# A change to a kernel

A Trainium2 kernel in raw Bass. Each change is traced through the code before it is run; then its result is given, and at the end why.

## The inputs

From the reference program:

~~~python
kernel_name = 'mk_decoder_preln_d1_seqx_r4_2eb16f'
~~~

The reference program's inputs, by name, type and shape:

~~~text
x: float32 [4, 512, 1024]
ctx_1024: float32 [4, 64, 256]
mask_SxS2_ff0: float32 [512, 64]
L0_attn_Wq: float32 [1024, 1024]
L0_attn_bq: float32 [1024]
L0_attn_Wk: float32 [512, 1024]
L0_attn_bk: float32 [512]
L0_attn_Wv: float32 [512, 1024]
L0_attn_bv: float32 [512]
L0_ffn_gate_q: int32 [3584, 1024]
L0_ffn_gate_absmax: float32 [57344]
L0_ffn_up_q: int32 [3584, 1024]
L0_ffn_up_absmax: float32 [57344]
L0_ffn_down_q: int32 [1024, 3584]
L0_ffn_down_absmax: float32 [57344]
~~~

## The kernel

This version passes the check below. Parts that the changes do not touch are left out, as marked.

~~~python
import math
import numpy as np
import concourse.bass as bass
from concourse import mybir
from collections import namedtuple
from contextlib import ExitStack
FP32 = mybir.dt.float32
FP16 = mybir.dt.float16
BF16 = mybir.dt.bfloat16
INT32 = mybir.dt.int32
ALU = mybir.AluOpType
ACT = mybir.ActivationFunctionType
AX_X = mybir.AxisListType.X
B, T, C = 4, 512, 1024
# ... lines 15 to 17 left out
P = 128
CT = C // P
QT = T // P
RT = B * QT
# ... lines 22 to 24 left out
MC = M // P
GROUPS = MC // 2
HALF = 512
EPS = 1e-5
W_SCALE = 256.0
F_SCALE = 512.0
H_SCALE = 16.0
# ... lines 32 to 47 left out
class Memory:
    def __init__(self, nc, ctx):
        def sb(name, shape, dt):
            return ctx.enter_context(nc.sbuf_tensor(name, shape, dt))
# ... lines 52 to 76 left out
        self.w_h = sb("w_h", [P, CT, 4 * HALF], FP16)
        self.w_l = sb("w_l", [P, CT, 4 * HALF], FP16)
# ... lines 79 to 85 left out
        self.vx_l = sb("vx_l", [P, KVX, 2 * (D + 1)], FP16)
        self.x_unit = sb("x_unit", [P, 2, QT, 2, P], FP32)
        self.x_row = sb("x_row", [P, 2, C], FP32)
        self.xT = sb("xT", [P, QT, 2, CT, P], FP16)
        self.x1T = sb("x1T", [P, 2, CT, P], FP16)
        self.xn = sb("xn", [P, 2, C], FP32)
# ... lines 92 to 94 left out
        self.q_rows = sb("q_rows", [P, 2, 2 * PAIRS, T], FP16)
        self.k_rows = sb("k_rows", [P, 2, PAIRS, T], FP16)
        self.ps = ctx.enter_context(nc.psum_tensor("ps", [P, 8, HALF], FP32))
        self.bank = [self.ps[:, i, :] for i in range(8)]
        units = [self.x_unit[:, n, :, :, :].rearrange("p q a r -> p (q a r)") for n in range(2)]
        self.last_row = [self.x_row[:, 0, :]] + units + [self.x_row[:, 1, :]]
        self.feed_homes(arena)
    def feed_homes(self, arena):
        def flat(buf, dims):
            return buf[:].rearrange(f"p {dims} -> p ({dims})")
        def pieces(buf, size):
            return [buf[:, at:at + size] for at in range(0, buf.shape[1], size)]
        KT = CT // 2
        w_h, w_l = flat(self.w_h, "c n"), flat(self.w_l, "c n")
        q_rows, k_rows = flat(self.q_rows, "b s t"), flat(self.k_rows, "b s t")
        x1T, xT = flat(self.x1T, "a c n"), flat(self.xT, "q a c n")
# ... lines 111 to 114 left out
        block = 2 * KT * HALF
# ... lines 116 to 120 left out
        last = arena[:, 3 * strip:4 * strip]
        self.c_first = last[:, 0:2 * HALF].rearrange("p (n t) -> p n t", n=2)
        self.copies = [x1T.bitcast(FP32).rearrange("p (n t) -> p n t", n=2),
                       last[:, 2 * HALF:4 * HALF].rearrange("p (n t) -> p n t", n=2),
                       self.last_row[0].rearrange("p (n t) -> p n t", n=2)]
        self.sums = [[self.proj32[:, n, :] for n in range(2)] + pieces(nat, HALF),
# ... lines 127 to 133 stand in the diff
        self.line_first, self.line = held + [p_l[1][:, 0:HALF]], held + [self.p32[:, 2, :]]
        self.quarter_first = pieces(p_h[0], HALF) + pieces(p_h[1], HALF)
        self.quarter = pieces(xT[:, block:2 * block].bitcast(FP32), HALF)
        self.w_sum_first, self.w_sum = pieces(p_l[0], HALF), [self.p32[:, n, :] for n in range(2)]
# ... lines 138 to 153 stand in the diff
    M1, M2, M3, M4, M5, M6, M7 = range(7)
    X_ORDER = (M2, M5, M1, M3, M7, M4, M6)
    CUT = (M2, M4, M1, M3, M6, M5, M7)
    CUT_AT = {m: n for n, m in enumerate(CUT)}
# ... lines 158 to 163 left out
    PRODUCTS = (M2, M1, M3, M6, M4, M5, M7)
    POS = {m: n for n, m in enumerate(PRODUCTS)}
    DRAWN = (2, 3, 0, 1, 4, 5, 6, 7)
    PS_LINE = 6
    def __init__(self, nc, ctx, t, dram):
        def sb(name, shape, dt):
            return ctx.enter_context(nc.sbuf_tensor(name, shape, dt))
        def sem(name):
            return ctx.enter_context(nc.semaphore(name))
        self.nc, self.t, self.dram = nc, t, dram
# ... lines 174 to 185 left out
        self.x_low = sem("fx_low")
# ... lines 187 to 190 left out
        self.scaled = sem("scaled")
        self.w_summed = sem("w_summed")
        self.w_high = sem("fw_high")
# ... lines 194 to 200 stand in the diff
        return self.t.last_row[j % 4] if which else self.t.xn[:, j % 2, :]
# ... lines 202 to 259 left out
        for dst, (which, half) in zip(self.turned_banks(j), (((0, 0), (1, 1)), ((1, 0), (0, 1)))[phase]):
# ... lines 261 to 272 left out
    def sum_turned(self, dve, j, n):
        first, second = [self.t.bank[at] for at in self.turned_banks(j)]
# ... lines 275 to 294 left out
    def x_cut_low(self, pool, j, n):
        m = self.X_ORDER[n]
        pool.wait_ge(self.x_high, 7 * j + n + 1)
        self.nc.gpsimd.tensor_tensor(self.x_part(j, m, 1), self.x_source(j, n), self.x_part(j, m, 0), ALU.subtract)\
            .then_inc(self.x_low, 1)
    def tile_at(self, t):
# ... lines 301 to 307 stand in the diff
        return (self.t.w_sum if k else self.t.w_sum_first)[self.SUM_SLOT[m]]
# ... lines 309 to 312 left out
    def load_tile(self, sp, t):
        chunk, kind, half = self.tile_at(t)
        cols = slice(HALF * half, HALF * half + HALF)
        if t == 0:
            sp.wait_ge(self.x_low, 7 * self.SET)
        if t >= 2:
            sp.wait_ge(self.lined, self.NL * (t - 1))
        sp.dma_start(self.t.codes[:, t % 2, :], self.dram["codes"][chunk, kind, :, cols])\
            .then_inc(self.codes_loaded[t % 2], 16)
        if t >= 2:
            sp.wait_ge(self.scaled, t - 1)
        for s in range(2):
            sp.dma_start(self.t.scales[P // 2 * s:P // 2 * (s + 1), t % 2, :],
                         self.dram["scales"][chunk, kind, s:s + 1, cols].broadcast_to([P // 2, HALF]))\
                .then_inc(self.scales_loaded[t % 2], 16)
    def draw(self, act, t, part):
        if part == 0:
            act.wait_ge(self.codes_loaded[t % 2], 16 * (t // 2 + 1))
        for m in self.DRAWN[4 * part:4 * part + 4]:
            side, n = m % 2, m // 2
            if t >= 1:
                act.wait_ge(self.lut, self.LUT * (t - 1) + (self.LUT, self.LUT - 1, 1, 2, 3, 4, 5, self.LUT)[m])
            slope, intercept = (UPPER_LINES, LOWER_LINES)[side][n]
            out = self.line(t, side, n) if n else self.maximum(side)
            if n == 0:
                op = self.nc.scalar.activation(out, self.t.codes[:, t % 2, :], ACT.Relu, scale=slope,
                                               bias=(self.t.above, self.t.below)[side])
            else:
                op = self.nc.scalar.activation(out, self.t.codes[:, t % 2, :], ACT.Copy, scale=slope, bias=intercept)
            op.then_inc(self.lined, 1)
    def greater(self, dve, t, ops):
        for n in ops:
# ... lines 345 to 348 left out
            held, other = self.maximum(side), self.line(t, side, n // 2 + 1)
            self.nc.vector.tensor_tensor(other if n == self.LUT - 2 else held, held, other, ALU.max).then_inc(self.lut, 1)
# ... lines 351 to 362 stand in the diff
        pool.wait_ge(self.scales_loaded[t % 2], 32 * (t // 2 + 1))
        pool.wait_ge(self.lut, self.LUT * (t + 1))
        self.nc.gpsimd.tensor_tensor(self.quarter(t), self.quarter(t), self.t.scales[:, t % 2, :], ALU.mult)\
            .then_inc(self.scaled, 1)
    def sum_w(self, pool, k, m):
        a, b, op = self.SUM_OF[m]
        pool.wait_ge(self.scaled, 4 * k + max(a, b) + 1)
        M1, M2, M5, M6, M7 = self.M1, self.M2, self.M5, self.M6, self.M7
        last = {M2: (k - 1, M7), M1: (k - 1, M5), M6: (k, M2), M5: (k, M1), M7: (k, M6)}[m]
        if last[0] >= 0:
            pool.wait_ge(self.w_low, 7 * last[0] + self.CUT_AT[last[1]] + 1)
        self.nc.gpsimd.tensor_tensor(self.w_sum(k, m), self.quarter(4 * k + a), self.quarter(4 * k + b), op)\
            .then_inc(self.w_summed, 1)
    def w_source(self, k, m):
        return self.quarter(4 * k + self.DIRECT[m]) if m in self.DIRECT else self.w_sum(k, m)
    def cut_high(self, act, k, m):
        if m in self.DIRECT:
            act.wait_ge(self.scaled, 4 * k + self.DIRECT[m] + 1)
# ... lines 381 to 392 stand in the diff
        return ctx.enter_context(nc.sbuf_tensor(name, shape, dt))
    def sem(name):
        return ctx.enter_context(nc.semaphore(name))
    x_unit = t.x_unit
    x_row = t.x_row
    xT = t.xT
    x1T = t.x1T
# ... lines 400 to 404 left out
    xn = t.xn
# ... lines 406 to 438 left out
    w_high = sem("w_high")
    w_low = sem("w_low")
# ... lines 441 to 491 left out
    x_low = sem("x_low")
# ... lines 493 to 503 left out
    M1, M2, M3, M4, M5, M6, M7 = range(7)
# ... lines 505 to 780 left out
        for kind in range(3):
# ... lines 782 to 922 left out
        def ln_turn(at, half, dst, free=()):
# ... lines 924 to 1579 left out
def feed_forward(nc, ctx, block, t, feed, rest, dram):
    def sem(name):
        return ctx.enter_context(nc.semaphore(name))
# ... lines 1583 to 1589 stand in the diff
    left_done = sem("left_done")
# ... lines 1591 to 1616 stand in the diff
    def c32(s, n):
# ... lines 1618 to 1678 stand in the diff
            feed.load_tile(sp, at)
        for k in range(NK):
# ... lines 1681 to 1763 stand in the diff
        x_lows(4, range(4))
# ... lines 1765 to 1770 left out
        x_lows(7, range(7))
# ... lines 1772 to 1783 stand in the diff
            k, nb = s // 2, s % 2
            pe.wait_ge(w_low, 7 * k + CUT_AT[m] + 1)
            if m == M4:
                pe.wait_ge(copied, 2 * s + 1)
# ... lines 1788 to 1796 left out
            for n in range(3 * KT):
                c = n // 3
                w, x = ((0, 0), (0, 1), (1, 0))[n % 3]
                mm = nc.tensor.matmul(out, t.fw[k % 2][m][:, w, P * c:P * c + P], feed.x_of(nb, m, x, c),
# ... lines 1801 to 1803 left out
        def product_set(s):
            if s == 1:
                pe.wait_ge(x_low, 56)
            if s >= 2:
                pe.wait_ge(right_done, s - 1)
            for m in PRODUCTS:
                multiply(s, m)
# ... lines 1811 to 1836 stand in the diff
        for n, m in enumerate(PRODUCTS):
            multiply(0, m)
            if n in (1, 3, 5):
# ... lines 1840 to 1861 stand in the diff
                pass
            elif (s - 1) // 2 % 2:
                act.wait_ge(h_done, h_tile((s - 1) // 4, (s - 1) % 2, (C11, C22)[n]) + 1)
# ... lines 1865 to 1887 stand in the diff
            tiles = tiles_of(k, nb)
            last = s - 1
            highs = boxed_after(s)
            feed.draw(act, tiles[0], 0)
            if s >= 1:
                copy(s, 0)
# ... lines 1894 to 1925 stand in the diff
        def copies(j):
            for n in range(2):
                feed.copy_turned(act, j, n)
        def highs(j, ns):
# ... lines 1930 to 1946 left out
        act.wait_ge(right_done, 1)
        act.wait_ge(x_low, 49)
        highs(7, range(7))
# ... lines 1950 to 1962 stand in the diff
            dve.wait_ge(product, 7 * s + POS[M3] + 1)
            dve.wait_ge(copied, 2 * s + 1)
            nc.vector.tensor_tensor(c32(s, 1), ps_bank(s, 2), c32(s, 1), ALU.subtract).then_inc(differed, 1)
        def times_gate(s, c, src):
            i, nb = s // 4, s % 2
            out = h32(nb, c)
            dve.wait_ge(silu_done, 8 * i + 4 * nb + {C21: 1, C12: 2, C22: 3, C11: 4}[c])
            nc.vector.scalar_tensor_tensor(out, src, H_SCALE / F_SCALE, out, ALU.mult, ALU.mult).then_inc(h_done, 1)
        def left(s):
            i, nb, up = s // 4, s % 2, s // 2 % 2
# ... lines 1973 to 1979 stand in the diff
            i, nb, up = s // 4, s % 2, s // 2 % 2
# ... lines 1981 to 1987 stand in the diff
            i, nb, up = s // 4, s % 2, s // 2 % 2
            dve.wait_ge(product, 7 * s + POS[(M4, M5)[n]] + 1)
# ... lines 1990 to 1997 left out
        def look_up(at):
            feed.greater(dve, at, range(LUT - 1))
            feed.subtract(dve, at)
        def finish(s):
            right(s)
# ... lines 2003 to 2018 stand in the diff
                    dve.wait_ge(left_done, s + 1)
# ... lines 2020 to 2041 stand in the diff
        sums(4)
# ... lines 2043 to 2053 left out
            right_sum(0, n)
        finish(0)
# ... lines 2056 to 2066 stand in the diff
        feed = Feed(nc, ctx, t, dram)
        block = ctx.enter_context(nc.Block())
        rest = attention(nc, ctx, block, t, feed, dram)
        feed_forward(nc, ctx, block, t, feed, rest, dram)
def kernel(x, ctx_1024, mask_SxS2_ff0, L0_attn_Wq, L0_attn_bq, L0_attn_Wk, L0_attn_bk, L0_attn_Wv, L0_attn_bv,
# ... lines 2072 to 2104 left out
    dram = {name: nc.dram_tensor("in_" + name, a.shape, mybir.dt.from_np(a.dtype), kind="ExternalInput").ap()
            for name, a in arrays.items()}
    dram["x1"] = nc.dram_tensor("x1", [B, T, C], FP32, kind="Internal").ap()
# ... lines 2108 to 2114 stand in the diff
    return result.results[0]["out"].reshape(B, T, C)
~~~

## The check

Each version is built for the chip and then run in the instruction-level simulator with its race detector on. The run must end, and the outputs must be finite and agree with the reference within bounds. A version can fail by a data race, a semaphore race, a deadlock, NaN or inf, wrong values, a read of memory that it has not written, or a refusal by the build. The simulator fills memory that was never written with NaN and refuses most reads of bytes that still belong to an earlier tile.

## Change 1, to the kernel above

~~~diff
--- before.py
+++ after.py
@@ -127,7 +127,11 @@
                      [last[:, HALF * n:HALF * n + HALF] for n in range(4, 7)],
                      [row[:, at:at + HALF] for row in self.last_row[1:3] for at in (0, HALF)] + [self.xn[:, 0, 0:HALF]]]
         units = pieces(q_rows, 2 * HALF) + pieces(k_rows, 2 * HALF) + pieces(x1T, 2 * HALF)
-        self.fw = [[at.rearrange("p (a n) -> p a n", a=2) for at in units[7 * n:7 * n + 7]] for n in range(2)]
+        late = pieces(w_h, 2 * HALF) + pieces(w_l[:, 0:3 * block], 2 * HALF)
+        early, late = [[at[7 * n:7 * n + 7] for n in range(len(at) // 7)] for at in (units, late)]
+        self.fw = [[at.rearrange("p (a n) -> p a n", a=2) for at in slot] for slot in early]
+        self.fd = [[at.rearrange("p (a n) -> p a n", a=2) for at in slot]
+                   for slot in (early[0], late[0], early[1], late[1], late[2], late[3])]
         self.codes = flat(self.proj32, "a t").bitcast(INT32).rearrange("p (a t) -> p a t", a=2)
         self.scales = nat[:, 0:2 * HALF].rearrange("p (a t) -> p a t", a=2)
         held = pieces(w_l[:, 3 * block:4 * block].bitcast(FP32), HALF) + [nat[:, 2 * HALF:3 * HALF]]
@@ -138,16 +142,23 @@
         self.c32 = self.x_row[:, 0, :].rearrange("p (n t) -> p n t", n=2)
         self.h32 = pieces(xT[:, 0:block].bitcast(FP32), HALF) + pieces(unit[0], HALF) + pieces(unit[1], HALF)
         self.h_box = flat(self.xn, "n c")[:, 0:3 * HALF].bitcast(FP16).rearrange("p (s q a n) -> p s q a n", s=3, q=4, a=2)
-        self.down = pieces(q_rows[:, 0:6 * C], 2 * C) + pieces(w_h, 2 * C) + pieces(w_l[:, 0:6 * C], 2 * C)
+        row = self.x_row[:, 1, :]
+        self.h_sum = [row[:, 0:HALF], row[:, HALF:2 * HALF], flat(self.xn, "n c")[:, 3 * HALF:4 * HALF]]
         size = 7 * 2 * P
-        self.h_rows = pieces(w_l[:, 6 * C:6 * C + 3 * size], size) + pieces(k_rows[:, 0:2 * size], size) \
-            + [x1T[:, 0:size], self.x_row[:, 1, :].bitcast(FP16)[:, 0:size]]
+        whole = [self.x_unit[:].rearrange("p n q a r -> p (n q a r)").bitcast(FP16), flat(self.xn, "n c").bitcast(FP16)]
+        vx_l = self.vx_l[:].rearrange("p g n -> p (g n)")
+        self.h_first = [w_l[:, 3 * block - 7 * 2 * HALF + size * n:3 * block - 7 * 2 * HALF + size * (n + 1)] for n in range(4)]
+        self.h_slots = [[at[:, size * n:size * (n + 1)]] for at in whole for n in range(2)] + [[row.bitcast(FP16)[:, 0:size]]]
+        self.h_slots += [[whole[0][:, 2 * size:4 * C], whole[1][:, 2 * size:4 * C], row.bitcast(FP16)[:, size:2 * C],
+                          vx_l[:, 0:4 * P]]]
         self.y = [arena[:, C * r:C * r + C] for r in range(14)] + [xT[:, 0:block].bitcast(FP32)[:, C * r:C * r + C]
                                                                     for r in range(2)]
 class Feed:
     KT = CT // 2
     NK = 2 * GROUPS
     WT = 4 * NK
+    SLABS = (2, 3, 3, 3, 3)
+    NALL = NK + GROUPS
     NL, LUT = 8, 7
     BOXES = 3
     SET = 4
@@ -194,7 +205,6 @@
         self.w_low = sem("fw_low")
         self.product = sem("product")
         self.right_done = sem("right_done")
-        self.d_low = sem("d_low")
     def row(self, j, which):
         if j < self.SET:
             return (self.t.row_a, self.t.row_b)[which]
@@ -301,7 +311,20 @@
         if t < self.WT:
             k, j = t // 4, t % 4
             return k // 2 * 2 + (1, 1, 0, 0)[j], k % 2, (0, 1, 0, 1)[j]
-        return (t - self.WT) // 2, 2, t % 2
+        i, j = (t - self.WT) // 4, t % 4
+        return 2 * i + (0, 1, 0, 1)[j], 2, (1, 1, 0, 0)[j]
+    def parts(self, k):
+        return self.t.fw[k % 2] if k < self.NK else self.t.fd[(k - self.NK) % 6]
+    def slab_of(self, i):
+        return [s for s, n in enumerate(self.SLABS) for _ in range(n)][i]
+    def parts_free(self, k, m):
+        i, sets = k - self.NK, 2 * self.NK
+        if i <= 0 or i == 2:
+            before = k - 3 if i == 2 else k - 2
+            return 7 * (2 * before + 1) + self.POS[m] + 1
+        if i < 5:
+            return 7 * (sets - 1)
+        return 7 * (sets + 2 * QT * (self.slab_of(max(i - 6, 0)) + 1))
     def quarter(self, t):
         return (self.t.quarter_first if t < 4 else self.t.quarter)[t % 4]
     def w_sum(self, k, m):
@@ -351,12 +374,10 @@
     def subtract(self, dve, t):
         dve.wait_ge(self.lut, self.LUT * t + self.LUT - 1)
         k, j = t // 4, t % 4
-        if 8 <= t < self.WT + 4:
+        if t >= 8:
             dve.wait_ge(self.w_summed, 5 * (k - 1) + (3, 5, 4, 5)[j])
             if j in (1, 2):
                 dve.wait_ge(self.w_low, 7 * (k - 1) + (None, 2, 4)[j])
-        elif t >= self.WT + 4:
-            dve.wait_ge(self.d_low, t - 4 - self.WT + 1)
         self.nc.vector.tensor_tensor(self.quarter(t), self.maximum(0), self.line(t, 1, 3), ALU.subtract)\
             .then_inc(self.lut, 1)
     def scale(self, pool, t):
@@ -381,12 +402,48 @@
         else:
             act.wait_ge(self.w_summed, 5 * k + self.SUM_AT[m] + 1)
         if k >= 2:
-            act.wait_ge(self.product, 7 * (2 * (k - 2) + 1) + self.POS[m] + 1)
-        self.nc.scalar.activation(self.t.fw[k % 2][m][:, 0, :], self.w_source(k, m), ACT.Copy).then_inc(self.w_high, 1)
+            act.wait_ge(self.product, self.parts_free(k, m))
+        self.nc.scalar.activation(self.parts(k)[m][:, 0, :], self.w_source(k, m), ACT.Copy).then_inc(self.w_high, 1)
     def cut_low(self, pool, k, m):
         pool.wait_ge(self.w_high, 7 * k + self.CUT_AT[m] + 1)
-        self.nc.gpsimd.tensor_tensor(self.t.fw[k % 2][m][:, 1, :], self.w_source(k, m), self.t.fw[k % 2][m][:, 0, :],
+        self.nc.gpsimd.tensor_tensor(self.parts(k)[m][:, 1, :], self.w_source(k, m), self.parts(k)[m][:, 0, :],
                                      ALU.subtract).then_inc(self.w_low, 1)
+    def draw_tile(self, act, t):
+        k, j = t // 4, t % 4
+        M1, M2, M3, M4, M5, M6, M7 = range(7)
+        after = {0: ((), ()), 1: ((), ()), 2: ((M2, M4), ()), 3: ((M1, M3), (M6, M5, M7))}[j]
+        if k == self.NK + 1 and j == 0:
+            after = ((), (M5, M7))
+        for part in range(2):
+            self.draw(act, t, part)
+            for m in after[part]:
+                self.cut_high(act, k if j else k - 1, m)
+    def weigh_tile(self, pool, t):
+        k, j = t // 4, t % 4
+        M1, M2, M3, M4, M5, M6, M7 = range(7)
+        if j == 0:
+            self.scale(pool, t)
+            if k == self.NK + 1:
+                self.cut_low(pool, k - 1, M5)
+                self.cut_low(pool, k - 1, M7)
+        if j == 1:
+            self.scale(pool, t)
+            self.sum_w(pool, k, M2)
+        if j == 2:
+            self.cut_low(pool, k, M2)
+            self.cut_low(pool, k, M4)
+            self.scale(pool, t)
+            self.sum_w(pool, k, M1)
+            self.sum_w(pool, k, M6)
+        if j == 3:
+            self.cut_low(pool, k, M1)
+            self.cut_low(pool, k, M3)
+            self.scale(pool, t)
+            self.sum_w(pool, k, M5)
+            self.cut_low(pool, k, M6)
+            self.sum_w(pool, k, M7)
+            self.cut_low(pool, k, M5)
+            self.cut_low(pool, k, M7)
 Rest = namedtuple("Rest", "banks_free arena_free scores_done scores_turned row_done")
 def attention(nc, ctx, block, t, feed, dram):
     def sb(name, shape, dt):
@@ -1583,7 +1640,8 @@
     KT, NK, WT, LUT, BOXES = feed.KT, feed.NK, feed.WT, feed.LUT, feed.BOXES
     M1, M2, M3, M4, M5, M6, M7 = range(7)
     PRODUCTS, POS, CUT_AT = feed.PRODUCTS, feed.POS, feed.CUT_AT
-    product, right_done, d_low, w_low, x_low = feed.product, feed.right_done, feed.d_low, feed.w_low, feed.x_low
+    product, right_done, w_low, x_low = feed.product, feed.right_done, feed.w_low, feed.x_low
+    SLABS = feed.SLABS
     copied = sem("copied")
     differed = sem("differed")
     joined = sem("joined")
@@ -1591,26 +1649,36 @@
     right_summed = sem("right_summed")
     silu_done = sem("silu_done")
     h_done = sem("h_done")
+    h_summed = sem("h_summed")
     h_high = sem("h_high")
     h_low = sem("h_low")
     box_stored = [sem(f"box_stored{i}") for i in range(BOXES)]
-    d_high = sem("d_high")
     y_loaded = [sem(f"y_loaded{i}") for i in range(RT)]
-    h_loaded = [sem(f"h_loaded{i}") for i in range(7)]
-    down_done = sem("down_done")
+    first_loaded = [sem(f"first_loaded{i}") for i in range(2)]
+    h_loaded = [sem(f"h_loaded{i}") for i in range(2)]
     y_added = sem("y_added")
+    y11_added = sem("y11_added")
+    y22_added = sem("y22_added")
     out_stored = sem("out_stored")
     NSET = 2 * NK
     PS_OF = {M1: 0, M2: 1, M3: 2, M6: 3, M4: 1, M5: 2, M7: 0}
     C11, C12, C21, C22 = range(4)
     H_ORDER = (C22, C21, C12, C11)
     H_AT = {c: n for n, c in enumerate(H_ORDER)}
-    SLABS = (3, 4, 7, 7, 7)
+    ROWS = 2 * QT
     SLAB_AT = [sum(SLABS[:s]) for s in range(len(SLABS) + 1)]
-    NI = RT * len(SLABS)
-    D_SLOTS = 14
-    H_SLOTS = 7
-    LAST_TILE = WT + 2 * MC
+    ND = ROWS * len(SLABS)
+    LAST_TILE = 4 * feed.NALL
+    DOWN_SCALE = 1.0 / (H_SCALE * F_SCALE)
+    BOX = (M5, M7, M3, M2, M1, M4, M6)
+    BOX_AT = {m: n for n, m in enumerate(BOX)}
+    NBOX = 7 * NK
+    PLAIN = {M5: C22, M2: C11}
+    H_SUMS = (M7, M3, M1, M4, M6)
+    H_SUM_AT = {m: n for n, m in enumerate(H_SUMS)}
+    H_SUM_OF = {M7: (C21, C22, ALU.add), M3: (C12, C22, ALU.subtract), M1: (C11, C22, ALU.add),
+                M4: (C21, C11, ALU.subtract), M6: (C11, C12, ALU.add)}
+    BOXES_OF = {C22: 5, C21: 6, C12: 7, C11: 7}
     ps, h_box, y = t.ps, t.h_box, t.y
     def ps_bank(s, n):
         return ps[:, n + 4 * (s % 2) if n < 2 else n, :]
@@ -1618,61 +1686,108 @@
         return t.c32[:, n, :] if s else t.c_first[:, n, :]
     def h32(nb, c):
         return t.h32[4 * nb + c]
-    def down_weights(chunk):
-        return t.down[chunk % D_SLOTS].rearrange("p (a n) -> p a n", a=2)
-    def h_rows(slot):
-        return t.h_rows[slot].rearrange("p (c a n) -> p c a n", a=2, n=P)
     def tiles_of(k, nb):
-        if k + 1 < NK:
-            return [4 * (k + 1) + 2 * nb, 4 * (k + 1) + 2 * nb + 1]
-        return [WT + 3 * nb + n for n in range(3)]
-    def tiles_in(idx):
-        s, r = idx // RT, idx % RT
-        if s + 1 >= len(SLABS):
+        return [4 * (k + 1) + 2 * nb, 4 * (k + 1) + 2 * nb + 1]
+    FIRST = range(4 * (NK + 1), 4 * (NK + SLABS[0]))
+    def tiles_in(n):
+        slab, r = n // ROWS, n % ROWS
+        if slab + 1 >= len(SLABS):
             return []
-        lo, hi = 2 * SLAB_AT[s + 1], 2 * SLAB_AT[s + 2]
-        return [WT + lo + n for n in range((hi - lo) * r // RT, (hi - lo) * (r + 1) // RT)]
+        at, count = 4 * (NK + SLAB_AT[slab + 1]), 4 * SLABS[slab + 1]
+        return list(range(at + min(count, count * r // (ROWS - 1)), at + min(count, count * (r + 1) // (ROWS - 1))))
     def h_tile(i, nb, c):
         return 8 * i + 4 * nb + H_AT[c]
-    def h_at(n):
-        i, nb, c = n // 8, n // 4 % 2, H_ORDER[n % 4]
-        return 2 * i + (c in (C21, C22)), 2 * nb + (c in (C12, C22)), h32(nb, c)
+    def boxes_of(i, nb):
+        return [7 * (2 * i + nb) + n for n in range(7)]
+    def boxed_after(s):
+        last = s - 1
+        return boxes_of(last // 4, last % 2) if last >= 0 and last // 2 % 2 else []
+    def h_sum_index(b):
+        return 5 * (b // 7) + H_SUM_AT[BOX[b % 7]]
+    def box_source(b):
+        m, nb = BOX[b % 7], b // 7 % 2
+        return h32(nb, PLAIN[m]) if m in PLAIN else t.h_sum[h_sum_index(b) % 3]
+    def boxed(i, nb, c):
+        return 7 * (2 * i + nb) + BOXES_OF[c]
     def tiles_boxed(slot, before):
         return len(range(slot, before, BOXES))
-    def boxed_after(s):
-        last = s - 1
-        return [h_tile(last // 4, last % 2, c) for c in H_ORDER] if last >= 0 and last // 2 % 2 else []
+    def h_pieces(n, at):
+        slab, r = n // ROWS, n % ROWS
+        if slab == 0:
+            return [(t.h_first[2 * (r % 2) + at], 0, 7)]
+        out, first = [], 0
+        for piece in t.h_slots[3 * (r % 2) + at]:
+            count = piece.shape[1] // (2 * P)
+            out.append((piece, first, count))
+            first += count
+        return out
+    def h_part(n, at, m, half):
+        for piece, first, count in h_pieces(n, at):
+            if first <= BOX_AT[m] < first + count:
+                col = 2 * P * (BOX_AT[m] - first) + P * half
+                return piece[:, col:col + P]
+    def h_ready(n):
+        slab, r = n // ROWS, n % ROWS
+        if slab == 0:
+            return first_loaded[r % 2], 16 * SLABS[0] * (r // 2 + 1)
+        count = sum(len(t.h_slots[3 * (r % 2) + at]) for at in range(3))
+        return h_loaded[r % 2], 16 * count * (ROWS // 2 * (slab - 1) + r // 2 + 1)
+    def y_row(n, odd):
+        r = n % ROWS
+        return r // QT * 2 * QT + QT * odd + r % QT
+    def y_part(n, c):
+        row = y[y_row(n, c in (C12, C22))]
+        return row[:, 0:HALF] if c in (C11, C12) else row[:, HALF:2 * HALF]
     @block.sync
     def _(sp):
-        def store_h(n):
-            chunk, b, _ = h_at(n)
-            sp.wait_ge(h_low, n + 1)
-            sp.dma_start(dram["h"][QT * b:QT * b + QT, :, chunk, :].rearrange("q p n -> p q n"),
-                         h_box[:, n % BOXES, :, :, :].rearrange("p q a n -> p q (a n)"))\
-                .then_inc(box_stored[n % BOXES], 16)
-        def load_h(idx):
-            s, r = idx // RT, idx % RT
-            if idx == 0:
+        def store_h(b):
+            i, nb, at = b // 14, b // 7 % 2, b % 7
+            sp.wait_ge(h_low, b + 1)
+            sp.dma_start(dram["h"][QT * nb:QT * nb + QT, :, i, 2 * P * at:2 * P * at + 2 * P].rearrange("q p n -> p q n"),
+                         h_box[:, b % BOXES, :, :, :].rearrange("p q a n -> p q (a n)"))\
+                .then_inc(box_stored[b % BOXES], 16)
+        def load_h(n):
+            slab, r = n // ROWS, n % ROWS
+            if n == 0:
+                for slot in range(BOXES):
+                    sp.wait_ge(box_stored[slot], 16 * tiles_boxed(slot, 7 * 2 * SLABS[0]))
+            if n == ROWS:
+                for slot in range(BOXES):
+                    sp.wait_ge(box_stored[slot], 16 * tiles_boxed(slot, NBOX))
+            if n < 2:
                 sp.wait_ge(product, 7 * (NSET - 1))
-            if idx == 3:
-                sp.wait_ge(product, 7 * NSET)
-            if idx in (0, RT * (len(SLABS) - 1)):
-                for slot in range(BOXES):
-                    sp.wait_ge(box_stored[slot], 16 * tiles_boxed(slot, 8 * (GROUPS - 1) if idx == 0 else 8 * GROUPS))
-            if idx >= H_SLOTS:
-                sp.wait_ge(down_done, idx - H_SLOTS + 1)
-            sp.dma_start(h_rows(idx % H_SLOTS)[:, 0:SLABS[s], :, :].rearrange("p c a n -> p (c a n)"),
-                         dram["h"][r, :, SLAB_AT[s]:SLAB_AT[s + 1], :].rearrange("p c n -> p (c n)"))\
-                .then_inc(h_loaded[idx % H_SLOTS], 16)
+            elif n not in (ROWS, ROWS + 1):
+                sp.wait_ge(product, 7 * (NSET + n - 1))
+            for at in range(SLABS[slab]):
+                for piece, first, count in h_pieces(n, at):
+                    sp.dma_start(piece, dram["h"][r, :, SLAB_AT[slab] + at, 2 * P * first:2 * P * (first + count)])\
+                        .then_inc((h_loaded if slab else first_loaded)[r % 2], 16)
         def load_y(r):
             sp.dma_start(y[r], dram["x2"][r // QT, P * (r % QT):P * (r % QT) + P, :]).then_inc(y_loaded[r], 16)
+        def load_rows(n):
+            if n == 0:
+                sp.wait_ge(product, 7 * NSET)
+            if n == ROWS - 2:
+                sp.wait_ge(h_low, NBOX)
+            for odd in range(2):
+                load_y(y_row(n, odd))
+        def store_rows(n):
+            sp.wait_ge(y_added, 2 * (n + 1))
+            sp.wait_ge(y22_added, n + 1)
+            sp.wait_ge(right_done, NSET + n + 1)
+            for odd in range(2):
+                r = y_row(n, odd)
+                sp.dma_start(dram["out"][P * r:P * r + P, :], y[r]).then_inc(out_stored, 16)
         def half_step(k, nb):
             stores = boxed_after(2 * k + nb)
-            for n, at in enumerate(tiles_of(k, nb)):
-                for h in stores[2 * n:2 * n + 2]:
-                    store_h(h)
-                if at + 2 < LAST_TILE:
-                    feed.load_tile(sp, at + 2)
+            for h in stores[0:3]:
+                store_h(h)
+            feed.load_tile(sp, tiles_of(k, nb)[0] + 2)
+            for h in stores[3:5]:
+                store_h(h)
+            feed.load_tile(sp, tiles_of(k, nb)[1] + 2)
+            for h in stores[5:7]:
+                store_h(h)
         for j in range(6, 8):
             feed.load_pair(sp, j)
         for at in range(6, 8):
@@ -1681,83 +1796,87 @@
             for nb in range(2):
                 if (k, nb) != (0, 0):
                     half_step(k, nb)
-        for idx in range(3):
-            load_h(idx)
-        for h in range(8 * GROUPS - 4, 8 * GROUPS):
+        load_h(0)
+        load_h(1)
+        for at in FIRST[0:2]:
+            feed.load_tile(sp, at + 2)
+        load_rows(0)
+        for at in FIRST[2:4]:
+            feed.load_tile(sp, at + 2)
+        load_rows(1)
+        for h in boxes_of(GROUPS - 1, 1):
             store_h(h)
-        sp.wait_ge(product, 7 * NSET)
-        for r in range(4):
-            load_y(r)
-        for idx in range(3, H_SLOTS):
-            load_h(idx)
-        sp.wait_ge(h_low, 8 * GROUPS)
-        for r in range(4, RT):
-            load_y(r)
-        for idx in range(NI):
-            for at in tiles_in(idx):
+        for n in range(ND):
+            if 1 <= n < ND - 1:
+                load_h(n + 1)
+            if n + 2 < ROWS:
+                load_rows(n + 2)
+            for at in tiles_in(n):
                 if at + 2 < LAST_TILE:
                     feed.load_tile(sp, at + 2)
-            if idx >= NI - RT:
-                r = idx - NI + RT
-                sp.wait_ge(y_added, idx + 1)
-                sp.dma_start(dram["out"][P * r:P * r + P, :], y[r]).then_inc(out_stored, 16)
-            if idx >= 1 and idx + H_SLOTS - 1 < NI:
-                load_h(idx + H_SLOTS - 1)
+            if n - 1 >= ND - ROWS:
+                store_rows(n - 1)
+        store_rows(ND - 1)
         sp.wait_ge(out_stored, 16 * RT)
     @block.gpsimd
     def _(pool):
-        def down_low(at):
-            d = down_weights((at - WT) // 2)
-            cols = slice(HALF * (at % 2), HALF * (at % 2) + HALF)
-            pool.wait_ge(d_high, at - WT + 1)
-            nc.gpsimd.tensor_tensor(d[:, 1, cols], feed.quarter(at), d[:, 0, cols], ALU.subtract).then_inc(d_low, 1)
-        def hidden_low(n):
-            box = h_box[:, n % BOXES, :, :, :]
-            pool.wait_ge(h_high, n + 1)
-            nc.gpsimd.tensor_tensor(box[:, :, 1, :], h_at(n)[2].rearrange("p (q t) -> p q t", t=P), box[:, :, 0, :],
+        def hidden_low(b):
+            box = h_box[:, b % BOXES, :, :, :]
+            pool.wait_ge(h_high, b + 1)
+            nc.gpsimd.tensor_tensor(box[:, :, 1, :], box_source(b).rearrange("p (q t) -> p q t", t=P), box[:, :, 0, :],
                                     ALU.subtract).then_inc(h_low, 1)
         def join(s):
             pool.wait_ge(copied, 2 * s + 2)
             pool.wait_ge(differed, s + 1)
             nc.gpsimd.tensor_tensor(c32(s, 0), c32(s, 0), c32(s, 1), ALU.add).then_inc(joined, 1)
+        def add_22(n):
+            out = y_part(n, C22)
+            pool.wait_ge(left_done, NSET + n + 1)
+            pool.wait_ge(joined, NSET + n + 1)
+            nc.gpsimd.tensor_tensor(out, c32(NSET + n, 0), out, ALU.add).then_inc(y22_added, 1)
+        def add_11(n):
+            out = y_part(n, C11)
+            if n < ROWS:
+                pool.wait_ge(y_loaded[y_row(n, 0)], 16)
+            else:
+                pool.wait_ge(right_done, NSET + n - ROWS + 1)
+            pool.wait_ge(right_summed, 2 * (NSET + n) + 2)
+            nc.gpsimd.tensor_tensor(out, c32(NSET + n, 1), out, ALU.add).then_inc(y11_added, 1)
         def half_step(k, nb):
             s = 2 * k + nb
             tiles = tiles_of(k, nb)
             lows = boxed_after(s)
-            for n in lows[0:2]:
-                hidden_low(n)
-            if nb == 1 and k + 1 < NK:
+            for b in lows[0:3]:
+                hidden_low(b)
+            if nb == 1:
                 feed.cut_low(pool, k + 1, M2)
                 feed.cut_low(pool, k + 1, M4)
             feed.scale(pool, tiles[0])
             if nb == 0 and k >= 1:
                 feed.cut_low(pool, k, M5)
                 feed.cut_low(pool, k, M7)
-            if nb == 1 and k + 1 < NK:
+            if nb == 1:
                 feed.sum_w(pool, k + 1, M1)
             if s >= 1:
                 join(s)
-            if nb == 1 and k + 1 < NK:
+            if nb == 1:
                 feed.sum_w(pool, k + 1, M6)
-            for n in lows[2:4]:
-                hidden_low(n)
-            if nb == 1 and k + 1 < NK:
+            for b in lows[3:5]:
+                hidden_low(b)
+            if nb == 1:
                 feed.cut_low(pool, k + 1, M1)
                 feed.cut_low(pool, k + 1, M3)
             feed.scale(pool, tiles[1])
-            if nb == 0 and k + 1 < NK:
+            for b in lows[5:7]:
+                hidden_low(b)
+            if nb == 0:
                 if k == 0:
                     rest.scores_turned(pool)
                 feed.sum_w(pool, k + 1, M2)
-            if nb == 1 and k + 1 < NK:
+            if nb == 1:
                 feed.sum_w(pool, k + 1, M5)
                 feed.cut_low(pool, k + 1, M6)
                 feed.sum_w(pool, k + 1, M7)
-            if k + 1 == NK:
-                down_low(tiles[0])
-                feed.scale(pool, tiles[2])
-                down_low(tiles[1])
-                down_low(tiles[2])
         def x_lows(j, ns):
             for n in ns:
                 feed.x_cut_low(pool, j, n)
@@ -1772,12 +1891,22 @@
         for k in range(NK):
             for nb in range(2):
                 half_step(k, nb)
-        for n in range(8 * GROUPS - 4, 8 * GROUPS):
-            hidden_low(n)
-        for idx in range(NI):
-            for at in tiles_in(idx):
-                feed.scale(pool, at)
-                down_low(at)
+        lows = boxes_of(GROUPS - 1, 1)
+        for n, at in enumerate(FIRST):
+            feed.weigh_tile(pool, at)
+            for b in lows[2 * n:2 * n + 2]:
+                hidden_low(b)
+        for n in range(ND):
+            tiles = tiles_in(n)
+            if n >= 1:
+                add_11(n - 1)
+            for at in tiles[0:1]:
+                feed.weigh_tile(pool, at)
+            join(NSET + n)
+            add_22(n)
+            for at in tiles[1:]:
+                feed.weigh_tile(pool, at)
+        add_11(ND - 1)
     @block.tensor
     def _(pe):
         def multiply(s, m):
@@ -1811,26 +1940,35 @@
         def turn(j):
             for phase in range(2):
                 feed.turn(pe, j, phase)
-        def down(idx):
-            s, r = idx // RT, idx % RT
-            if idx == 0:
-                pe.wait_ge(right_done, NSET - 1)
-            if idx == 1:
-                pe.wait_ge(right_done, NSET)
-            if idx >= 3:
-                pe.wait_ge(y_added, idx - 2)
-            pe.wait_ge(h_loaded[idx % H_SLOTS], 16 * (idx // H_SLOTS + 1))
-            hT = h_rows(idx % H_SLOTS)
-            for n, chunk in enumerate(range(SLAB_AT[s], SLAB_AT[s + 1])):
-                if r == 0:
-                    pe.wait_ge(d_low, 2 * chunk + 2)
-                d = down_weights(chunk)
-                for m, (h, w) in enumerate(((0, 0), (0, 1), (1, 0))):
-                    for half in range(2):
-                        mm = nc.tensor.matmul(ps[:, 2 * (idx % 3) + half, :], hT[:, n, h, :],
-                                              d[:, w, HALF * half:HALF * half + HALF],
-                                              start=(n == 0 and m == 0), stop=(n == SLABS[s] - 1 and m == 2))
-            mm.then_inc(down_done, 1)
+        def down_multiply(n, m):
+            slab, r = n // ROWS, n % ROWS
+            s, count = NSET + n, SLABS[slab]
+            if r == 0:
+                pe.wait_ge(w_low, 7 * (NK + SLAB_AT[slab + 1] - 1) + CUT_AT[m] + 1)
+            if m == M2:
+                pe.wait_ge(*h_ready(n))
+            if m == M4:
+                pe.wait_ge(copied, 2 * s + 1)
+            if m == M5:
+                pe.wait_ge(differed, s + 1)
+            if m == M7:
+                pe.wait_ge(copied, 2 * s + 2)
+            if m == M3:
+                pe.wait_ge(right_summed, 2 * s)
+            if m == M6:
+                pe.wait_ge(left_done, s)
+            out = ps_bank(s, PS_OF[m])
+            for c in range(count):
+                w = feed.parts(NK + SLAB_AT[slab] + c)[m]
+                for a, (h, half) in enumerate(((0, 0), (1, 0), (0, 1))):
+                    mm = nc.tensor.matmul(out, h_part(n, c, m, h), w[:, half, :],
+                                          start=(c == 0 and a == 0 and m in (M1, M2, M3, M6)),
+                                          stop=(c == count - 1 and a == 2), skip_group_check=m in (M4, M5, M7))
+            mm.then_inc(product, 1)
+        def down_set(n):
+            pe.wait_ge(right_done, NSET + n - 1)
+            for m in PRODUCTS:
+                down_multiply(n, m)
         rest.banks_free(pe)
         turn(4)
         pe.wait_ge(x_low, 28)
@@ -1840,22 +1978,10 @@
                 turn(5 + n // 2)
         for s in range(1, NSET):
             product_set(s)
-        for idx in range(NI):
-            down(idx)
+        for n in range(ND):
+            down_set(n)
     @block.scalar
     def _(act):
-        def down_high(at):
-            chunk = (at - WT) // 2
-            act.wait_ge(feed.scaled, at + 1)
-            if chunk < 3:
-                act.wait_ge(product, 7 * (NSET - 2))
-            elif chunk < D_SLOTS:
-                act.wait_ge(product, 7 * (NSET - 1))
-            else:
-                s = max(n for n in range(len(SLABS)) if SLAB_AT[n] <= chunk - D_SLOTS)
-                act.wait_ge(down_done, RT * (s + 1))
-            nc.scalar.activation(down_weights(chunk)[:, 0, HALF * (at % 2):HALF * (at % 2) + HALF],
-                                 feed.quarter(at), ACT.Copy).then_inc(d_high, 1)
         def copy(s, n):
             act.wait_ge(product, 7 * s + (POS[M2], POS[M1])[n] + 1)
             if s == 0:
@@ -1865,23 +1991,35 @@
             else:
                 act.wait_ge((right_done, left_done)[n], s)
             nc.scalar.activation(c32(s, 1 - n), ps_bank(s, 1 - n), ACT.Copy).then_inc(copied, 1)
+        def down_copy(n, at):
+            s = NSET + n
+            act.wait_ge(product, 7 * s + (POS[M2], POS[M1])[at] + 1)
+            if n == 0:
+                act.wait_ge(h_done, h_tile(GROUPS - 1, 1, (C11, C22)[at]) + 1)
+            else:
+                act.wait_ge((y11_added, y22_added)[at], n)
+            nc.scalar.activation(c32(s, 1 - at), ps_bank(s, 1 - at), ACT.Copy, scale=DOWN_SCALE).then_inc(copied, 1)
         def silu(s, c):
             i, nb = s // 4, s % 2
             out = h32(nb, c)
             if c in (C21, C12):
                 act.wait_ge(product, 7 * s + (POS[M4] if c == C21 else POS[M5]) + 1)
                 if i >= 1:
-                    act.wait_ge(h_low, h_tile(i - 1, nb, c) + 1)
+                    act.wait_ge(h_low, boxed(i - 1, nb, c))
                 src = ps_bank(s, 1 if c == C21 else 2)
             else:
                 act.wait_ge((left_done if c == C22 else right_done), s + 1)
                 src = out
             nc.scalar.activation(out, src, ACT.Silu, scale=1.0 / F_SCALE).then_inc(silu_done, 1)
-        def hidden_high(n):
-            act.wait_ge(h_done, n + 1)
-            if n >= BOXES:
-                act.wait_ge(box_stored[n % BOXES], 16 * (n // BOXES))
-            nc.scalar.activation(h_box[:, n % BOXES, :, 0, :], h_at(n)[2].rearrange("p (q t) -> p q t", t=P),
+        def hidden_high(b):
+            m, i, nb = BOX[b % 7], b // 14, b // 7 % 2
+            if m in PLAIN:
+                act.wait_ge(h_done, h_tile(i, nb, PLAIN[m]) + 1)
+            else:
+                act.wait_ge(h_summed, h_sum_index(b) + 1)
+            if b >= BOXES:
+                act.wait_ge(box_stored[b % BOXES], 16 * (b // BOXES))
+            nc.scalar.activation(h_box[:, b % BOXES, :, 0, :], box_source(b).rearrange("p (q t) -> p q t", t=P),
                                  ACT.Copy).then_inc(h_high, 1)
         def half_step(k, nb):
             s = 2 * k + nb
@@ -1894,32 +2032,28 @@
             if last >= 0 and last // 2 % 2 == 0:
                 silu(last, C22)
                 silu(last, C11)
-            for n in highs[0:2]:
-                hidden_high(n)
-            if nb == 1 and k + 1 < NK:
+            for b in highs[0:3]:
+                hidden_high(b)
+            if nb == 1:
                 feed.cut_high(act, k + 1, M2)
                 feed.cut_high(act, k + 1, M4)
             feed.draw(act, tiles[0], 1)
             if s >= 1:
                 copy(s, 1)
-            for n in highs[2:4]:
-                hidden_high(n)
+            for b in highs[3:5]:
+                hidden_high(b)
             if nb == 0 and k >= 1:
                 feed.cut_high(act, k, M5)
                 feed.cut_high(act, k, M7)
             feed.draw(act, tiles[1], 0)
-            if nb == 1 and k + 1 < NK:
+            if nb == 1:
                 feed.cut_high(act, k + 1, M1)
                 feed.cut_high(act, k + 1, M3)
             feed.draw(act, tiles[1], 1)
-            if nb == 1 and k + 1 < NK:
+            for b in highs[5:7]:
+                hidden_high(b)
+            if nb == 1:
                 feed.cut_high(act, k + 1, M6)
-            if k + 1 == NK:
-                down_high(tiles[0])
-                for part in range(2):
-                    feed.draw(act, tiles[2], part)
-                down_high(tiles[1])
-                down_high(tiles[2])
             if s >= 1 and k % 2 == 0:
                 silu(s, C21)
                 silu(s, C12)
@@ -1950,13 +2084,19 @@
         for k in range(NK):
             for nb in range(2):
                 half_step(k, nb)
-        for n in range(8 * GROUPS - 4, 8 * GROUPS):
-            hidden_high(n)
-        for idx in range(NI):
-            for at in tiles_in(idx):
-                feed.draw(act, at, 0)
-                feed.draw(act, at, 1)
-                down_high(at)
+        highs = boxes_of(GROUPS - 1, 1)
+        for n, at in enumerate(FIRST):
+            feed.draw_tile(act, at)
+            for b in highs[2 * n:2 * n + 2]:
+                hidden_high(b)
+        for n in range(ND):
+            tiles = tiles_in(n)
+            for at in tiles[0:1]:
+                feed.draw_tile(act, at)
+            down_copy(n, 0)
+            down_copy(n, 1)
+            for at in tiles[1:]:
+                feed.draw_tile(act, at)
     @block.vector
     def _(dve):
         def differ(s):
@@ -1973,7 +2113,7 @@
             dve.wait_ge(product, 7 * s + POS[M6] + 1)
             dve.wait_ge(joined, s + 1)
             if not up and i >= 1:
-                dve.wait_ge(h_low, h_tile(i - 1, nb, C22) + 1)
+                dve.wait_ge(h_low, boxed(i - 1, nb, C22))
             out = c32(s, 0) if up else h32(nb, C22)
             nc.vector.tensor_tensor(out, ps_bank(s, 3), c32(s, 0), ALU.add).then_inc(left_done, 1)
         def right(s):
@@ -1981,7 +2121,7 @@
             dve.wait_ge(product, 7 * s + POS[M7] + 1)
             dve.wait_ge(right_summed, 2 * s + 2)
             if not up and i >= 1:
-                dve.wait_ge(h_low, h_tile(i - 1, nb, C11) + 1)
+                dve.wait_ge(h_low, boxed(i - 1, nb, C11))
             out = c32(s, 1) if up else h32(nb, C11)
             nc.vector.tensor_tensor(out, ps_bank(s, 0), c32(s, 1), ALU.add).then_inc(right_done, 1)
         def right_sum(s, n):
@@ -2003,16 +2143,31 @@
             if s // 2 % 2:
                 dve.wait_ge(right_done, s + 1)
                 times_gate(s, C11, c32(s, 1))
+        def hidden_sum(b):
+            m, at, nb = BOX[b % 7], b // 7, b // 7 % 2
+            one, other, op = H_SUM_OF[m]
+            dve.wait_ge(h_done, 4 * at + max(H_AT[one], H_AT[other]) + 1)
+            g = h_sum_index(b)
+            if g >= 3:
+                dve.wait_ge(h_low, 7 * ((g - 3) // 5) + BOX_AT[H_SUMS[(g - 3) % 5]] + 1)
+            nc.vector.tensor_tensor(t.h_sum[g % 3], h32(nb, one), h32(nb, other), op).then_inc(h_summed, 1)
         def half_step(k, nb):
             s = 2 * k + nb
             up = k % 2
             tiles = tiles_of(k, nb)
+            boxes = boxed_after(s)
             if s >= 2:
                 finish(s - 1)
+            for b in boxes[1:3]:
+                hidden_sum(b)
             look_up(tiles[0])
+            for b in boxes[4:5]:
+                hidden_sum(b)
             if s >= 1:
                 differ(s)
             feed.greater(dve, tiles[1], range(3))
+            for b in boxes[5:6]:
+                hidden_sum(b)
             if s >= 1:
                 left(s)
                 if up:
@@ -2020,22 +2175,51 @@
                     times_gate(s, C22, c32(s, 0))
             feed.greater(dve, tiles[1], range(3, LUT - 1))
             feed.subtract(dve, tiles[1])
-            if k + 1 == NK:
-                look_up(tiles[2])
+            for b in boxes[6:7]:
+                hidden_sum(b)
             if s >= 1:
                 for n, c in enumerate((C21, C12)):
                     if up:
                         dve.wait_ge(product, 7 * s + POS[(M4, M5)[n]] + 1)
                         times_gate(s, c, ps_bank(s, 1 + n))
                     right_sum(s, n)
-        def add_down(idx):
-            r = idx % RT
-            if idx < RT:
-                dve.wait_ge(y_loaded[r], 16)
-            dve.wait_ge(down_done, idx + 1)
-            at = 2 * (idx % 3)
-            nc.vector.scalar_tensor_tensor(y[r], ps[:, at:at + 2, :].rearrange("p a n -> p (a n)"),
-                                           1.0 / (H_SCALE * F_SCALE), y[r], ALU.mult, ALU.add).then_inc(y_added, 1)
+        def down_differ(n):
+            s = NSET + n
+            dve.wait_ge(product, 7 * s + POS[M3] + 1)
+            dve.wait_ge(copied, 2 * s + 1)
+            nc.vector.scalar_tensor_tensor(c32(s, 1), ps_bank(s, 2), DOWN_SCALE, c32(s, 1), ALU.mult, ALU.subtract)\
+                .then_inc(differed, 1)
+        def y_ready(n, c):
+            if n < ROWS:
+                dve.wait_ge(y_loaded[y_row(n, c in (C12, C22))], 16)
+            elif c == C22:
+                dve.wait_ge(y22_added, n - ROWS + 1)
+            else:
+                dve.wait_ge(y_added, 2 * (n - ROWS) + (1 if c == C21 else 2))
+        def down_left(n):
+            s, out = NSET + n, y_part(n, C22)
+            dve.wait_ge(product, 7 * s + POS[M6] + 1)
+            y_ready(n, C22)
+            nc.vector.scalar_tensor_tensor(out, ps_bank(s, 3), DOWN_SCALE, out, ALU.mult, ALU.add).then_inc(left_done, 1)
+        def down_sums(n):
+            s = NSET + n
+            for at, c in enumerate((C21, C12)):
+                out = y_part(n, c)
+                dve.wait_ge(product, 7 * s + POS[(M4, M5)[at]] + 1)
+                y_ready(n, c)
+                nc.vector.scalar_tensor_tensor(out, ps_bank(s, 1 + at), DOWN_SCALE, out, ALU.mult, ALU.add)\
+                    .then_inc(y_added, 1)
+                if at == 0:
+                    dve.wait_ge(joined, s + 1)
+                else:
+                    dve.wait_ge(right_summed, 2 * s + 1)
+                nc.vector.scalar_tensor_tensor(c32(s, 1), ps_bank(s, 1 + at), (DOWN_SCALE, -DOWN_SCALE)[at], c32(s, 1),
+                                               ALU.mult, ALU.add).then_inc(right_summed, 1)
+        def down_right(n):
+            s, out = NSET + n, y_part(n, C11)
+            dve.wait_ge(product, 7 * s + POS[M7] + 1)
+            dve.wait_ge(y11_added, n + 1)
+            nc.vector.scalar_tensor_tensor(out, ps_bank(s, 0), DOWN_SCALE, out, ALU.mult, ALU.add).then_inc(right_done, 1)
         def sums(j):
             for n in range(5):
                 feed.sum_turned(dve, j, n)
@@ -2056,11 +2240,29 @@
         for k in range(NK):
             for nb in range(2):
                 half_step(k, nb)
+        boxes = boxes_of(GROUPS - 1, 1)
+        look_up(FIRST[0])
         finish(NSET - 1)
-        for idx in range(NI):
-            for at in tiles_in(idx):
+        look_up(FIRST[1])
+        for b in boxes[1:3]:
+            hidden_sum(b)
+        look_up(FIRST[2])
+        hidden_sum(boxes[4])
+        look_up(FIRST[3])
+        for b in boxes[5:7]:
+            hidden_sum(b)
+        for n in range(ND):
+            tiles = tiles_in(n)
+            if n >= 1:
+                down_right(n - 1)
+            for at in tiles[0:1]:
                 look_up(at)
-            add_down(idx)
+            down_differ(n)
+            down_left(n)
+            for at in tiles[1:]:
+                look_up(at)
+            down_sums(n)
+        down_right(ND - 1)
 def decoder_layer(nc, dram):
     with ExitStack() as ctx:
         t = Memory(nc, ctx)
@@ -2108,7 +2310,7 @@
     dram["x2"] = nc.dram_tensor("x2", [B, T, C], FP32, kind="Internal").ap()
     dram["xT"] = nc.dram_tensor("xT_parts", [2, QT, P, 2 * C], FP16, kind="Internal").ap()
     dram["nat"] = nc.dram_tensor("nat_parts", [2, 3, P, 2 * T], FP16, kind="Internal").ap()
-    dram["h"] = nc.dram_tensor("h_parts", [RT, P, MC, 2 * P], FP16, kind="Internal").ap()
+    dram["h"] = nc.dram_tensor("h_parts", [2 * QT, P, GROUPS, 7 * 2 * P], FP16, kind="Internal").ap()
     dram["out"] = nc.dram_tensor("out", [B * T, C], FP32, kind="ExternalOutput").ap()
     decoder_layer(nc, dram)
     result = run_bass_kernel_spmd(nc, [{"in_" + name: a for name, a in arrays.items()}], core_ids=[0])
~~~

### Trace

1. The hunks, in order.
   - Memory: `fw` is kept, and `fd` adds six slots of seven parts over `q_rows`, `k_rows`, `x1T`, `w_h` and `w_l`. `down` and `h_rows` go; `h_sum`, `h_first` and `h_slots` come, over `x_row`, `xn`, `x_unit`, `vx_l` and `w_l`.
   - Feed: `SLABS`, `NALL`, new `tile_at`, `parts`, `parts_free`, `draw_tile`, `weigh_tile`; `d_low` goes.
   - feed_forward names: `h_summed`, `first_loaded`, `h_loaded`, `y11_added`, `y22_added`, `BOX`, `H_SUMS`, and index helpers.
   - sync: box stores, `load_h`, `load_rows`, `store_rows`, tail order.
   - gpsimd: seven boxes per unit, `add_22`, `add_11`, tail.
   - tensor: `down_multiply`, seven products into the banks of `PS_OF`.
   - scalar: `down_copy`, `hidden_high` by box, tail.
   - vector: `hidden_sum`, `down_*`, tail.
   - DRAM `h` becomes `[2 * QT, P, GROUPS, 7 * 2 * P]`.

2. Sizes. The new `SLABS` sum to 14, and the old ones summed to 28 chunks, so GROUPS = 14, NK = 28, NSET = 56, WT = 112, LAST_TILE = 168, ROWS = 8, ND = 40, NBOX = 196. `late` has 16 pieces of `w_h` and 12 of `w_l[:, 0:12288]`, which is 28, four slots of seven. `early` is the 14 units as before. The shapes close.

3. Do `h_first` and `fd` overlap while both are live? `h_first` starts at 12288 - 7168 = 5120 and covers 4 * 1792 = 7168 elements, exactly `late[3]`, which is `fd[5]`. Its first user is i = 5, where `parts_free` gives 7 * (56 + 8), after all of slab 0. i = 0 reuses `early[0]` after sets 52 and 53; i = 2 reuses `early[1]` after set 55 (`before = k - 3` = 27). i = 6 and 7 wait for slab 0, i = 8 for slab 1. Closed. i = 1, 3 and 4 wait for 7 * 55; the removed `down_high` used the same count for `w_h` and `w_l`, and the owners of those bytes in set 55 are in lines left out.

4. Are the six `h_slots` complete? `x_unit` and `xn` give two runs of 1792 each with 512 left over; `x_row[:, 1]` gives 1792 and 256. The last slot is 512 + 512 + 256 + 512 = 1792, or 2 + 2 + 1 + 2 = 7 parts. The load of n = 8 waits for all 196 boxes stored, so `h32`, `h_sum` and `h_box` are done with. Closed.

5. Algebra. For down tiles `tile_at` gives (chunk, half) = (0, 1), (1, 1), (0, 0), (1, 0), which is A21, A22, A11, A12 with the output half first; up tiles give the same order. `H_SUM_OF` and `PLAIN` give the matching B operands: M1 takes C11 + C22, M3 takes C12 - C22, M7 takes C21 + C22. `y_part` puts C11 and C12 in the first columns, and `y_row` uses odd for C12 and C22. It agrees.

6. Does `h32` stay valid long enough? `BOXES_OF` is 5 for C22 (last read by M1, box 4), 6 for C21 (M4, box 5), 7 for C12 and C11 (M6, box 6). `hidden_sum` with g >= 3 waits for `h_low` of the box of g - 3. Closed.

7. Order inside a half step that has boxes. The scalar queue runs highs 0..2, 3..4, 5..6. Box 3 of a unit needs box 0 stored, and the sync half step begins `for h in stores[0:3]` before its first `load_tile`. Boxes 5 and 6 need boxes 2 and 3 stored; box 3 is stored after `load_tile(tiles[0] + 2)`, which needs tile `tiles[0]` drawn and scaled, and both come before highs 5..6. No cycle there.

8. The tail lacks that interleaving, so is it also free of a cycle? The last half step is s = 55, where `boxed_after(55)` is the unit of set 54, boxes 182..188. The last unit, `boxes_of(13, 1)`, is boxes 189..195, handled only after the loops. FIRST is tiles 116..119.

   Scalar queue: `feed.draw_tile(act, at)` followed by `for b in lows`-style slices `highs[2 * n:2 * n + 2]`:
   - draw 116, highs 189 and 190;
   - draw 117, highs 191 and 192;
   - draw 118, highs 193 and 194;
   - draw 119, high 195.

   Sync queue: `load_h(0)`, `load_h(1)`, tiles 118 and 119, `load_rows(0)`, tiles 120 and 121, `load_rows(1)`, and only then `for h in boxes_of(GROUPS - 1, 1): store_h(h)`.

9. The wait of `hidden_high(192)`: `act.wait_ge(box_stored[b % BOXES], 16 * (b // BOXES))` is `box_stored[0] >= 16 * 64` = 1024. Stores into slot 0 from earlier half steps are boxes 0, 3, ..., 186, which are 63 stores and 1008. The missing 16 can come only from the store of box 189, because 189 % 3 = 0 and `box_stored` has no other incrementing line than `store_h`.

10. Can sync reach the store of 189 first? Its load of tile 120 has `sp.wait_ge(self.lined, self.NL * (t - 1))` = 8 * 119 = 952. `draw` increments `lined` eight times a tile, so after tiles 0..117 it is 8 * 118 = 944. The next eight come from drawing tile 118, which the scalar queue reaches only after `hidden_high(192)`. So scalar waits for the store of 189, sync waits for tile 118 to be drawn, and each holds the other.

11. Could another route break the circle? The scalar queue is strict FIFO in the Trainium skill's account of engine queues, so tile 118's activations cannot pass a blocked instruction. Sync likewise executes its waits in program order. The loads before tile 120 can proceed: tiles 118 and 119 need only 116 and 117 drawn and scaled, and `load_rows(0)` needs product 392. Gpsimd can finish `hidden_low(189)` to 191, but that issues no store. Nothing depends on timing, on M's exact value, or on a left-out line.

12. The rest, briefly. In the down products `M4`, `M5` and `M7` wait for `copied`, `differed` and `copied` before continuing in banks 1, 2 and 0 (5, 2 and 4 in odd sets), and `M3` and `M6` wait for `right_summed` and `left_done`. `add_22` and `add_11` use only SBUF operands on gpsimd, so they are legal. `h_loaded` has no two rows of one parity in flight, since the load of n + 2 waits for set n. No earlier fault shows.

13. Weighing: step 10 is a closed cycle between the scalar and sync queues, met in the tail after set 55 and before any down output, on every schedule. The up sets before it show no failing line. The forecast is that the run stops with `box_stored[0]` at 1008 against 1024 and `lined` at 944 against 952.

Verdict before the run: it deadlocks (chance of passing: 3 in 100).

### Result

The version deadlocked.

~~~text
DeadlockException: Deadlock detected!
simulate(): machine quiescent with 8 timeline(s) still parked — deadlock:
  Core 0: ACT waits for DVE, DVE waits for ACT.
  Core 0: ACT is stuck at I-36121 (EventSemaphore, just before kernel.py:2022): h_summed (Sem212) is 135 and must be >= 136. DVE I-41535 (TensorTensor, kernel.py:2153) would add 1, but comes 13 instructions after I-41514, where DVE is stuck; 4 more instructions would add to it.
  Core 0: DVE is stuck at I-41514 (TensorTensor, kernel.py:373): lined (Sem118) is 936 and must be >= 939. ACT I-36125 (Activation, kernel.py:364) would add 1, but comes 3 instructions after I-36121, where ACT is stuck; 407 more instructions would add to it.
  Core 0: PE is stuck at I-29680 (EventSemaphore, just before kernel.py:1964): fw_low (Sem123) is 203 and must be >= 204. PL I-23269 (TensorTensor, kernel.py:409) would add 1, but comes 7 instructions after I-23257, where PL is stuck; 90 more instructions would add to it.
  Core 0: PL is stuck at I-23257 (TensorTensor, kernel.py:1826): h_high (Sem213) is 190 and must be >= 191. ACT I-36122 (Activation, kernel.py:2022) would add 1, but comes 1 instruction after I-36121, where ACT is stuck; 5 more instructions would add to it.
  Core 0: SP is stuck at I-20982 (DMACopy, kernel.py:343): lined (Sem118) is 936 and must be >= 944. ACT I-36125 (Activation, kernel.py:364) would add 1, but comes 3 instructions after I-36121, where ACT is stuck; 407 more instructions would add to it.
~~~

## Trying a fix

ACT stops in `hidden_high(190)`: box 190 is M7, sum index 135, so `h_summed` must reach 136. DVE runs `look_up(FIRST[1])`, tile 117, before `hidden_sum(190)` and needs `lined` 939; ACT has drawn tiles 0 to 116, 936, and draws 117 only after box 190. The change's vector tail set this off. `hidden_sum(boxes[5])`, 194, likewise follows `look_up(FIRST[3])`, yet ACT boxes 194 before drawing 119. SP's 944 is tile 119's load, a consequence. Step 10's cycle lies behind it: box 192 needs 189 stored, whereas SP first loads tile 120. The repair below forms 190 and 191 before tile 117's look-up and 194 before 119's, and stores 189 before tile 120's load. Reordering DVE and SP keeps ACT's and PL's matching two-box steps.

~~~diff
--- before.py
+++ after.py
@@ -1799,12 +1799,11 @@
         load_h(0)
         load_h(1)
-        for at in FIRST[0:2]:
+        stores = boxes_of(GROUPS - 1, 1)
+        for n, at in enumerate(FIRST):
             feed.load_tile(sp, at + 2)
-        load_rows(0)
-        for at in FIRST[2:4]:
-            feed.load_tile(sp, at + 2)
-        load_rows(1)
-        for h in boxes_of(GROUPS - 1, 1):
-            store_h(h)
+            for h in stores[2 * n:2 * n + 2]:
+                store_h(h)
+            if n % 2:
+                load_rows(n // 2)
         for n in range(ND):
             if 1 <= n < ND - 1:
@@ -2244,12 +2243,12 @@
         look_up(FIRST[0])
         finish(NSET - 1)
-        look_up(FIRST[1])
         for b in boxes[1:3]:
             hidden_sum(b)
+        look_up(FIRST[1])
         look_up(FIRST[2])
-        hidden_sum(boxes[4])
+        for b in boxes[4:6]:
+            hidden_sum(b)
         look_up(FIRST[3])
-        for b in boxes[5:7]:
-            hidden_sum(b)
+        hidden_sum(boxes[6])
         for n in range(ND):
             tiles = tiles_in(n)
~~~

Sums 190 and 191 need `h_low` 187 and 188, both reached in the last half step; 194 needs 191, which follows box 190. Stores 189 and 190 then come after tile 118's load, 191 and 192 after 119's, so boxes 192 to 195 find their slots stored. All counts and buffers stay, and row loads only move later. The remaining risk is the down phase, not yet run: its buffers rest partly on left-out lines, though its queue orders close on paper. Chance of passing: 81 in 100.

The patched version passed the check.

The run confirms that the patched version ends and agrees with the reference; it was not run on a chip. The patch cures the fault by order. Of the sums it moves ahead of tile 117's look-up, only 190 had to move: ACT reaches box 191 after drawing 117, so 191 could have stayed behind that look-up. Storing 189 before tile 120's load would not have been enough by itself: boxes 193 and 194 precede the draw of tile 119, so 190 and 191 must also be stored before tile 121's load, as they are in the patch. No run tested the vector hunk alone, so the store cycle behind the first rests on the code. Given up: `load_rows(0)` now waits behind the stores of boxes 189 to 192, and `load_rows(1)` behind all seven.

## Why change 1 failed

The code's waits and the Trainium skill's strict FIFO queues decide it: a blocked instruction blocks those behind it. Before the change, the last boxes waited only for `h_done` and their stores, and ACT's boxes and SP's stores both preceded the down tiles of the loop over `NI`. The semaphores and orders are the program's own, so a chip would hang as well (not run).

The trace in hindsight. The predicted outcome came by a cycle other than the reported one. Steps 8 to 10 found a real scalar/sync cycle, but execution stops at box 190 first; that cycle was never reached in a run, and the patched version removes it too.

Step 11, "The loads before tile 120 can proceed": 119 does need 117 drawn, but tile 117 is undrawn, so SP parks on 119's load. Step 11, "Gpsimd can finish `hidden_low(189)` to 191": `h_high` stays at 190, so 190 blocks. Step 12, "No earlier fault shows": the ACT/DVE cycle is earlier. Step 13, "`lined` at 944 against 952": it is 936, against 944 on SP; and ACT stops on `h_summed`, not on `box_stored[0]`.

Step 8 listed the scalar and sync tails without the vector one. Step 3 left i = 1, 3 and 4 to omitted lines.

To carry over. When a tail interleaves tile work with work on earlier results across in-order queues, list the order of every engine, the vector queue included, and for each wait check that its producer does not stand, directly or through the waits of other queues, behind a step the waiter has yet to issue.
